# A change to a kernel

A Trainium2 kernel in Tile for eight cores. Each change is traced through the code before it is run; then its result is given, and at the end why.

## The inputs

From the reference program:

~~~python
kernel_name = 'mk_xattn_ffn_d2_seqx_r8_c3dc7c'
~~~

The reference program's inputs, by name, type and shape, before any split over the cores:

~~~text
x: bfloat16 [8, 128, 512]
ctx_4096: bfloat16 [8, 128, 512]
L0_xattn_Wq: bfloat16 [1536, 512]
L0_xattn_Wk: bfloat16 [384, 512]
L0_xattn_Wv: bfloat16 [384, 512]
L0_xattn_Wo: bfloat16 [512, 1536]
L0_ffn_gate_w: bfloat16 [512, 8]
L0_ffn_up_w: bfloat16 [512, 1024]
L0_ffn_down_w: bfloat16 [1024, 512]
L0_ffn_fc1_w: bfloat16 [512, 256]
L0_ffn_fc2_w: bfloat16 [256, 512]
L0_ffn_expert_w: bfloat16 [256, 256]
L0_ffn_ln_gamma: bfloat16 [512]
L0_ffn_ln_beta: bfloat16 [512]
L1_xattn_Wq: bfloat16 [512, 4096]
L1_xattn_bq: bfloat16 [4096]
L1_xattn_Wkv: bfloat16 [512, 2048]
L1_xattn_bkv: bfloat16 [2048]
L1_xattn_Wo: bfloat16 [4096, 512]
L1_xattn_bo: bfloat16 [512]
L1_ffn_W: bfloat16 [512, 512]
L1_ffn_b: bfloat16 [512]
L1_ffn_A: bfloat16 [512, 32]
L1_ffn_Bmat: bfloat16 [32, 512]
L1_ffn_LiMEs: bfloat16 [8, 32]
~~~

## The kernel

This version passes the check below.

~~~python
import concourse.bass as bass
from concourse import mybir
from concourse.libnrt import PhysicalAddress, get_dma_mask_from_physical, logical_to_physical_core_id
from concourse.masks import make_identity
ACT = mybir.ActivationFunctionType
ALU = mybir.AluOpType
AX = mybir.AxisListType
BF = mybir.dt.bfloat16
F32 = mybir.dt.float32
ALLC = ("core_a", "core_b", "hbm")
def input_shard_spec():
    return {
        "x": (ALLC, None, None),
        "ctx_4096": (ALLC, None, None),
    }
PIECES = [(c, slice(64 * h, 64 * h + 64)) for c in range(2) for h in range(2)]
ORDER0 = """
    q0@P qe0@D q1@P s0a@P qe1@A s0b@P m0a@D v1@P m0b@D e0a@A s1a@P v0@P ve1@D e0b@A m1a@D q2@P e1a@A s1b@P
    qe2@A t0@P m1b@D ve0@A s2a@P s2b@P e1b@A m2a@D q3@P pT0@D e2a@A m2b@D pv0@P qe3@A t1@P e2b@A rc0@D o0@D
    s3a@P bc1@P pT1@A m3a@D s3b@P t2@P m3b@D e3a@A pv1@P pT2@D ot0@P bc0@P e3b@A oT0@D bt@P pv2@P rc1@D o1@D
    btc@A bce0@A t3@P rc2@D bce1@A ot1@P pT3@D wo0@P oT1@A o2@D pv3@P ot2@P rc3@D wo1@P oT2@A o3@D ot3@P
    wo2@P oT3@A wo3@P
""".split()
ORDER1 = """
    q0@P k1f@A dg@P at@P k1e@A rsb@D q1@P xm@D ate@A qr0@D q2@P bce2@A qe0@D qr1@D qe2@A s0@P q3@P m0@D qe1@G
    e0@A s2@P qe3@D q4@P m2@D rc0@D s3@P e2@A qe4@D n0@G s1@P q5@P m3@D m1@D e3@A s4@P rc2@D q6@P qe5@D m4@D
    n2@G e1@A t0@P rc3@D s5@P qe6@D q7@P pT0@D n3@D e4@A pv0@P s6@P rc1@D qe7@D n1@G t2@P t3@P pT2@D o0@A s7@P
    rc4@D m5@D pv2@P pT3@A wo0a@P n4@D o2@A pv3@P wo0b@P e5@A o3@D t1@P t4@P m6@D wo2a@P e6@A rc5@D pT1@D wo2b@P
    n5@G pT4@D pal@P pv1@P m7@D pv4@P wo3b@P o1@A rc6@D n6@D wo3a@P e7@A wo1b@P wale@D t5@P t6@P o4@A pT5@D
    wo1a@P rc7@D pT6@D pv5@P n7@D wo4a@P o5@A pv6@P t7@P o6@D wo5a@P pT7@A wo4b@P pv7@P wo5b@P o7@A wo6b@P
    wo7b@P wo6a@P wo7a@P
""".split()
RAW = (0, 1)
def route(src, dst):
    a, b = logical_to_physical_core_id(src), logical_to_physical_core_id(dst)
    to = PhysicalAddress.from_phys(b, node_id=0)
    return to.rid, to.pnc, get_dma_mask_from_physical(a, b)
def send_to(cc, arm, dst, out_ap, in_ap, sem):
    rid, pnc, mask = route(arm.logical, dst)
    cc.remote_dma(out_ap, in_ap, remote_sem=sem, pid=pnc, routing_id=rid, dma_engine_mask=mask)
def send_out(tc, cc, allf, fin):
    for arm in tc.SwitchCoreId(engines=[mybir.EngineType.Pool], n=128):
        rank = arm.logical % 8
        first = arm.logical - rank
        for n, (c, rows) in enumerate(PIECES):
            if rank:
                send_to(cc, arm, first, allf[n][rows, rank - 1, :], fin[rows, 256 * c:256 * c + 256], cc.sems[1 + n])
            else:
                cc.wait_inc(cc.sems[1 + n], sum(bin(route(first + r, first)[2]).count("1") for r in range(1, 8)),
                            acquire=[allf[n][rows, :, :]])
def kernel(tc, ins, outs):
    nc = tc.nc
    out = outs[0]
    P = 128
    with (
        tc.sbuf_pool(name="w", bufs=1) as wp,
        tc.sbuf_pool(name="st", bufs=2) as st,
        tc.sbuf_pool(name="rot", bufs=2) as rot,
        tc.psum_pool(name="pmm", bufs=2) as pmm,
        tc.psum_pool(name="psc", bufs=3) as psc,
        tc.psum_pool(name="ptp", bufs=2) as ptp,
        tc.psum_pool(name="pacc", bufs=1) as pacc,
    ):
        ones_sq = wp.tile([P, P], BF, name="ones_sq")
        nc.vector.memset(ones_sq[:], 1.0)
        ones_row = ones_sq[0:1, :]
        ones_col = ones_sq[:, 0:1]
        zero = wp.tile([P, 512], BF, name="zero")
        nc.vector.memset(zero[:], 0.0)
        ident = wp.tile([P, P], BF, name="ident")
        eps = wp.tile([P, 1], F32, name="eps")
        nc.vector.memset(eps[:], 1e-5)
        def load(name, shape, src, eng=nc.sync, **kw):
            t = wp.tile(shape, BF, name=name, **kw)
            eng.dma_start(out=t[:], in_=src)
            return t
        def loadT(name, shape, srcs, eng=nc.sync, **kw):
            t = wp.tile(shape, BF, name=name, **kw)
            at = 0
            for src in srcs:
                n = src.shape[0]
                eng.dma_start_transpose(out=t[:, :, at:at + n], in_=src)
                at += n
            return t
        x_in = load("x_in", [P, 512], ins["x"][0, :, :])
        nc.scalar.preload_act_table_set("natural_log_exp_and_others")
        wkT = loadT("wkT", [P, 4, 384], [ins["L0_xattn_Wk"][:, :]], tag="wkT")
        hT = wp.tile([P, 4, P], BF, name="hT")
        ctxT = wp.tile([P, 4, P], BF, name="ctxT")
        nc.sync.dma_start_transpose(out=ctxT[:], in_=ins["ctx_4096"][0, :, :])
        wqT = []
        for g in range(4):
            wqT.append(loadT(f"wqT{g}", [P, 4, 384], [ins["L0_xattn_Wq"][384 * g:384 * g + 384, :]], tag=f"a{g}",
                             eng=nc.sync))
            if g == 1:
                wvT = loadT("wvT", [P, 4, 384], [ins["L0_xattn_Wv"][:, :]], tag="wvT")
        woT = loadT("woT", [P, 12, 512], [ins["L0_xattn_Wo"][:, :]], tag="woT")
        wkv_src = ins["L1_xattn_Wkv"][:, :].rearrange("(k p) e -> p k e", p=P)
        wv1 = load("wv1", [P, 4, 1024], wkv_src[:, :, 1024:2048])
        gate_w = wp.tile([P, 4, 8], BF, name="gate_w")
        fc1_w = load("fc1_w", [P, 4, 256], ins["L0_ffn_fc1_w"][:, :].rearrange("(k p) e -> p k e", p=P))
        up_w = load("up_w", [P, 4, 1024], ins["L0_ffn_up_w"][:, :].rearrange("(k p) e -> p k e", p=P), tag="half0")
        exp_w = wp.tile([P, 2, 256], BF, name="exp_w")
        brow = wp.tile([48, P], BF, name="brow")
        vrows = wp.tile([1, 3, 512], BF, name="vrows")
        beta = wp.tile([P, 512], BF, name="beta")
        gamma = wp.tile([P, 512], BF, name="gamma")
        b_bc = wp.tile([P, 512], BF, name="b_bc")
        down_w = load("down_w", [P, 8, 512], ins["L0_ffn_down_w"][:, :].rearrange("(k p) e -> p k e", p=P), tag="half1")
        fc2_w = load("fc2_w", [P, 2, 512], ins["L0_ffn_fc2_w"][:, :].rearrange("(k p) e -> p k e", p=P))
        wk1 = wp.tile([P, 4, 1024], BF, name="wk1")
        for h in range(2):
            nc.sync.dma_start(out=wk1[:, :, 512 * h:512 * h + 512], in_=wkv_src[:, :, 512 * h:512 * h + 512])
        bo_row = load("bo_row", [1, 512], ins["L1_xattn_bo"][:].rearrange("(o d) -> o d", o=1))
        wq1_src = ins["L1_xattn_Wq"][:, :].rearrange("(k p) e -> p k e", p=P)
        wo1_src = ins["L1_xattn_Wo"][:, :].rearrange("(h p) e -> p h e", p=P)
        wq1, wo1 = [], []
        def load_wo1(h):
            wo1.append(load(f"wo1_{h}", [P, 8, 512], wo1_src[:, 8 * h:8 * h + 8, :], tag="woT" if h == 3 else f"wo1_{h}"))
        for g in range(8):
            wq1.append(load(f"wq1_{g}", [P, 4, 512], wq1_src[:, :, 512 * g:512 * g + 512]))
            if g == 1:
                a_w = load("a_w", [P, 4, 32], ins["L1_ffn_A"][:, :].rearrange("(k p) r -> p k r", p=P))
                w16T = wp.tile([P, 4, 16], BF, name="w16T")
                nc.sync.dma_start_transpose(out=w16T[:], in_=ins["L1_ffn_W"][0:16, :])
                limT = load("limT", [32, 8], ins["L1_ffn_LiMEs"][:, :].rearrange("e r -> r e"))
        for h in range(4):
            wo1.append(wp.tile([P, 8, 512], BF, name=f"wo1_{h}", tag="woT" if h == 3 else f"wo1_{h}"))
            for i in range(2):
                rows = slice(4 * i, 4 * i + 4)
                nc.sync.dma_start(out=wo1[h][:, rows, :], in_=wo1_src[:, 8 * h + 4 * i:8 * h + 4 * i + 4, :])
        wT = loadT("wT", [P, 4, 512], [ins["L1_ffn_W"][:, :]])
        lcol = load("lcol", [P, 2], ins["L1_ffn_LiMEs"][:, :].rearrange("(h e) r -> (e r) h", h=2))
        b4 = wp.tile([P, 512], BF, name="b4")
        for i in range(4):
            nc.sync.dma_start(out=b4[32 * i:32 * i + 32, :], in_=ins["L1_ffn_Bmat"][:, :])
        def vcopy(dst, src):
            nc.vector.tensor_copy(dst, src)
        def scopy(dst, src):
            nc.scalar.copy(dst, src)
        def lnstats(src, eps=eps):
            stats = st.tile([P, 6], F32, name="stats", tag="stats")
            nc.vector.bn_stats(stats[:], src)
            return lnfinish(stats, eps)
        def lnfinish(stats, eps):
            mv = st.tile([P, 2], F32, name="mv", tag="mv")
            nc.vector.bn_aggr(mv[:], stats[:].rearrange("p c s -> p (c s)") if len(stats.shape) == 3 else stats[:])
            rstd = st.tile([P, 1], F32, name="rstd", tag="rstd")
            nc.scalar.activation(rstd[:], mv[:, 1:2], ACT.Ln, bias=eps[:], scale=1.0)
            nc.scalar.activation(rstd[:], rstd[:], ACT.Exp, scale=-0.5)
            return mv, rstd
        def layernorm(src):
            mv, rstd = lnstats(src)
            xn = st.tile([P, 512], BF, name="xn", tag="xn")
            nc.vector.tensor_scalar(xn[:], src, mv[:, 0:1], rstd[:], ALU.subtract, ALU.mult)
            return xn
        def transpose4(dst, src):
            tp = ptp.tile([P, 8, P], BF, name="tp", tag="tp")
            for k in range(4):
                nc.tensor.transpose(tp[:, k, :], src[:, k * P:(k + 1) * P], ident[:])
            vcopy(dst[:], tp[:, 0:4, :])
        def transpose_halves(dst, src):
            for i in range(2):
                tp = ptp.tile([P, 8, P], BF, name="tp", tag="tp")
                for k in range(2):
                    nc.tensor.transpose(tp[:, k, :], src[:, (2 * i + k) * P:(2 * i + k + 1) * P], ident[:])
                (vcopy if i else scopy)(dst[:, 2 * i:2 * i + 2, :], tp[:, 0:2, :])
        def mmtile():
            return pmm.tile([P, 512], F32, name="mm", tag="mm")
        halves = []
        allf = []
        def keep_warm(n):
            for _ in range(n):
                ps = mmtile()
                nc.tensor.matmul(ps[:], lhsT=ones_sq[:], rhs=zero[:], start=True, stop=True)
        def emit():
            sel = wp.tile([P, 64, 2], BF, name="sel")
            mask = wp.tile([P, 1], F32, name="mask")
            bm = wp.tile([P, 16], F32, name="bm")
            bmh = wp.tile([P, 8], F32, name="bmh")
            mbias = wp.tile([P, 1], F32, name="mbias")
            odd = ident[:].rearrange("p (a t) -> p a t", t=2)[:, :, 1:2]
            make_identity(nc, ident[:])
            keep_warm(8)
            vaug = wp.tile([P, 2, 4, 97], BF, name="vaug")
            nc.gpsimd.memset(vaug[:, :, :, 96:97], 1.0)
            nc.gpsimd.dma_start(out=exp_w[:], in_=ins["L0_ffn_expert_w"][:, :].rearrange("(k p) e -> p k e", p=P))
            nc.gpsimd.dma_start(out=gate_w[:], in_=ins["L0_ffn_gate_w"][:, :].rearrange("(k p) e -> p k e", p=P))
            twos = wp.tile([2, 2, P], BF, name="twos")
            nc.gpsimd.tensor_scalar(twos[:], ident[0:2, 0:2].unsqueeze(2).to_broadcast([2, 2, P]), 2.0, None, ALU.mult)
            kT = wp.tile([96, 4, 256], BF, name="kT")
            mv, rstd = lnstats(x_in[:])
            xn0 = st.tile([P, 512], BF, name="xn", tag="xn")
            for i in range(2):
                half = slice(256 * i, 256 * i + 256)
                nc.vector.tensor_scalar(xn0[:, half], x_in[:, half], mv[:, 0:1], rstd[:], ALU.subtract, ALU.mult)
            acc0 = pacc.tile([P, 512], F32, name="acc", tag="acc")
            nc.tensor.matmul(acc0[:], lhsT=ident[:], rhs=x_in[:], start=True, stop=False)
            transpose_halves(hT, xn0)
            kps = [psc.tile([P, 512], F32, name="sc", tag="sc") for _ in range(2)]
            for c, src in enumerate((ctxT, hT)):
                for g2 in range(2):
                    for i in range(2):
                        for k in range(4):
                            nc.tensor.matmul(kps[g2][0:96, 256 * c + i * P:256 * c + i * P + P],
                                             lhsT=wkT[:, k, (2 * g2 + i) * 96:(2 * g2 + i) * 96 + 96], rhs=src[:, k, :],
                                             start=(k == 0), stop=(k == 3))
            for g2 in range(2):
                nc.scalar.mul(kT[:, 2 * g2:2 * g2 + 2, :].rearrange("p g (c t) -> p c g t", c=2),
                              kps[g2][0:96, :].rearrange("p (c g t) -> p c g t", c=2, g=2), 96 ** -0.5)
            d = [dict() for _ in range(4)]
            first_last = {"wo": 0}
            for i, name in enumerate(("L0_ffn_ln_beta", "L0_ffn_ln_gamma", "L1_ffn_b")):
                nc.gpsimd.dma_start(out=vrows[:, i, :], in_=ins[name][:].rearrange("(o d) -> o d", o=1))
            nc.gpsimd.dma_start(out=brow[0:32, :], in_=ins["L1_xattn_bq"][:].rearrange("(h d) -> h d", d=P))
            nc.gpsimd.dma_start(out=brow[32:48, :], in_=ins["L1_xattn_bkv"][:].rearrange("(h d) -> h d", d=P))
            def copy_on(eng):
                return scopy if eng == "A" else vcopy
            def q_(g, eng):
                ps = mmtile()
                for i in range(4):
                    for k in range(4):
                        nc.tensor.matmul(ps[0:96, i * P:(i + 1) * P], lhsT=wqT[g][:, k, i * 96:i * 96 + 96],
                                         rhs=hT[:, k, :], start=(k == 0), stop=(k == 3))
                d[g]["qps"] = ps
            def qe_(g, eng):
                qT = rot.tile([96, 4, P], BF, name="qT", tag="A", bufs=8)
                copy_on(eng)(qT[:], d[g]["qps"][0:96, :].rearrange("p (g s) -> p g s", g=4))
                d[g]["q"] = qT
            def v_(c, eng):
                ps = mmtile()
                for k in range(4):
                    nc.tensor.matmul(ps[:, 0:384], lhsT=(ctxT, hT)[c][:, k, :], rhs=wvT[:, k, :],
                                     start=(k == 0), stop=(k == 3))
                d[c]["vps"] = ps
            def ve_(c, eng):
                copy_on(eng)(vaug[:, c, :, 0:96], d[c]["vps"][:, 0:384].rearrange("p (g d) -> p g d", g=4))
            def s_(g, eng, h):
                sc = psc.tile([P, 512], F32, name="sc", tag="sc")
                for i in range(2):
                    nc.tensor.matmul(sc[:, i * 256:i * 256 + 256], lhsT=d[g]["q"][:, 2 * h + i, :],
                                     rhs=kT[:, g, :], start=True, stop=True)
                d[g]["sc", h] = sc
            def m_(g, eng, h):
                nm = rot.tile([P, 2], F32, name="nm", tag="nm", bufs=8)
                nc.vector.tensor_reduce(nm[:], d[g]["sc", h][:].rearrange("p (h s) -> p h s", h=2),
                                        AX.X, ALU.max, negate=True)
                d[g]["nm", h] = nm
            def e_(g, eng, h):
                if h == 0:
                    d[g]["p"] = rot.tile([P, 4, 256], BF, name="pr0", tag="B", bufs=4)
                for i in range(2):
                    nc.scalar.activation(d[g]["p"][:, 2 * h + i, :], d[g]["sc", h][:, i * 256:i * 256 + 256], ACT.Exp,
                                         bias=d[g]["nm", h][:, i:i + 1])
            def t_(g, eng):
                tp = ptp.tile([P, 8, P], BF, name="tp", tag="tp")
                for j in range(4):
                    for c in range(2):
                        nc.tensor.transpose(tp[:, 2 * j + c, :], d[g]["p"][:, j, c * P:(c + 1) * P], ident[:])
                d[g]["tp"] = tp
            def pT_(g, eng):
                pT = rot.tile([P, 8, P], BF, name="pT", tag="C", bufs=3)
                copy_on(eng)(pT[:], d[g]["tp"][:])
                d[g]["pT"] = pT
            def pv_(g, eng):
                po = mmtile()
                pov = po[:, 0:388].rearrange("p (h d) -> p h d", h=4)
                for j in range(4):
                    for c in range(2):
                        nc.tensor.matmul(pov[:, j, :], lhsT=d[g]["pT"][:, 2 * j + c, :], rhs=vaug[:, c, g, :],
                                         start=(c == 0), stop=(c == 1))
                d[g]["po"] = pov
            def rc_(g, eng):
                rs = rot.tile([P, 4, 1], F32, name="rs", tag="rs", bufs=4)
                nc.vector.reciprocal(rs[:], d[g]["po"][:, :, 96:97])
                d[g]["rs"] = rs
            def o_(g, eng):
                o_sb = rot.tile([P, 4, 96], BF, name="o_sb", tag="D", bufs=4)
                nc.vector.tensor_tensor(o_sb[:], d[g]["po"][:, :, 0:96], d[g]["rs"][:].to_broadcast([P, 4, 96]), ALU.mult)
                d[g]["o"] = o_sb
            def ot_(g, eng):
                of = d[g]["o"][:].rearrange("p h d -> p (h d)")
                tp = ptp.tile([P, 8, P], BF, name="tp", tag="tp")
                for i in range(3):
                    nc.tensor.transpose(tp[:, i, :], of[:, i * P:(i + 1) * P], ident[:])
                d[g]["otp"] = tp
            def oT_(g, eng):
                oT = rot.tile([P, 3, P], BF, name="oT", tag="E", bufs=5)
                copy_on(eng)(oT[:], d[g]["otp"][:, 0:3, :])
                d[g]["oT"] = oT
            def wo_(g, eng):
                first_last["wo"] += 1
                for i in range(3):
                    b = 3 * g + i
                    nc.tensor.matmul(acc0[:], lhsT=d[g]["oT"][:, i, :], rhs=woT[:, b, :], start=False,
                                     stop=(first_last["wo"] == 4 and i == 2))
            def bt_(_, eng):
                d[0]["btp"] = ptp.tile([P, 8, P], BF, name="tp", tag="tp")
                nc.tensor.transpose(d[0]["btp"][:, 0, 0:48], brow[:], ident[0:48, 0:48])
            def btc_(_, eng):
                scopy(bT[:], d[0]["btp"][:, 0, 0:48])
            def bc_(i, eng):
                d[i]["bc"] = psc.tile([P, 512], F32, name="sc", tag="sc")
                nc.tensor.matmul(d[i]["bc"][:], lhsT=ones_row, rhs=vrows[:, i, :], start=True, stop=True)
            def bce_(i, eng):
                scopy((beta, gamma, b_bc)[i][:], d[i]["bc"][:])
            def run(order, ops):
                for token in order:
                    name, eng = token.split("@")
                    op = name.rstrip("0123456789ab")
                    rest = name[len(op):]
                    if name in ops:
                        op, rest = name, ""
                    half = (rest[-1] == "b",) if rest and rest[-1] in "ab" else ()
                    rest = rest.rstrip("ab")
                    ops[op](int(rest or 0), eng, *half)
            k1T = wp.tile([P, 8, P], BF, name="k1T")
            bT = wp.tile([P, 48], F32, name="bT")
            bks = wp.tile([P, 8], F32, name="bks")
            v1 = wp.tile([P, 1024], BF, name="v1")
            def k1mm(g2):
                ps = psc.tile([P, 512], F32, name="sc", tag="sc")
                for i in range(4):
                    g = 4 * g2 + i
                    for k in range(4):
                        nc.tensor.matmul(ps[:, i * P:(i + 1) * P], lhsT=wk1[:, k, g * P:(g + 1) * P],
                                         rhs=ctxT[:, k, :], start=(k == 0), stop=(k == 3))
                def evac():
                    for i in range(4):
                        g = 4 * g2 + i
                        nc.scalar.activation(k1T[:, g, :], ps[:, i * P:(i + 1) * P], ACT.Identity,
                                             bias=bks[:, g:g + 1], scale=128 ** -0.5)
                return evac
            def v1mm(j):
                ps = psc.tile([P, 512], F32, name="sc", tag="sc")
                for k in range(4):
                    nc.tensor.matmul(ps[:], lhsT=ctxT[:, k, :], rhs=wv1[:, k, 512 * j:512 * j + 512],
                                     start=(k == 0), stop=(k == 3))
                return lambda: scopy(v1[:, 512 * j:512 * j + 512], ps[:])
            run(ORDER0, dict(q=q_, qe=qe_, v=v_, ve=ve_, s=s_, m=m_, e=e_, t=t_, pT=pT_, pv=pv_, rc=rc_, o=o_, ot=ot_,
                             oT=oT_, wo=wo_, bt=bt_, btc=btc_, bc=bc_, bce=bce_))
            xr1 = wp.tile([P, 512], BF, name="xr1")
            mean1 = st.tile([P, 1], F32, name="mean1", tag="mean1")
            nc.scalar.activation(xr1[:], acc0[:], ACT.Copy, scale=1.0 / 512, accum_out=mean1[:])
            for i in range(2):
                half = slice(256 * i, 256 * i + 256)
                nc.vector.tensor_scalar(xr1[:, half], acc0[:, half], mean1[:], None, ALU.subtract)
            v1mm(0)()
            ps1 = psc.tile([P, 512], F32, name="sc", tag="sc")
            def v1part(k):
                nc.tensor.matmul(ps1[:], lhsT=ctxT[:, k, :], rhs=wv1[:, k, 512:1024], start=(k == 0), stop=(k == 3))
            x1T = wp.tile([P, 4, P], BF, name="x1T")
            tps = [ptp.tile([P, 8, P], BF, name="tp", tag="tp") for _ in range(2)]
            for i in range(2):
                v1part(i)
                for k in range(2):
                    nc.tensor.transpose(tps[i][:, k, :], xr1[:, (2 * i + k) * P:(2 * i + k + 1) * P], ident[:])
                (vcopy if i else scopy)(x1T[:, 2 * i:2 * i + 2, :], tps[i][:, 0:2, :])
            v1part(2)
            stats = st.tile([P, 6], F32, name="stats", tag="stats")
            nc.vector.bn_stats(stats[:], acc0[:])
            xb = wp.tile([P, 512], F32, name="xb", tag="wkT")
            v1e = lambda: scopy(v1[:, 512:1024], ps1[:])
            sxb = wp.tile([P, 1], F32, name="sxb")
            nc.vector.scalar_tensor_tensor(xb[:], acc0[:], 1.0, beta[:], ALU.mult, ALU.add, accum_out=sxb[:])
            mv = st.tile([P, 2], F32, name="mv", tag="mv")
            nc.vector.bn_aggr(mv[:], stats[:])
            nc.vector.tensor_scalar(bks[:], bT[:, 32:40], 128 ** -0.5, None, ALU.mult)
            eps1 = wp.tile([P, 1], F32, name="eps1")
            psl = psc.tile([P, 512], F32, name="sc", tag="sc")
            for k in range(4):
                for l in range(2):
                    nc.tensor.matmul(psl[:, l * P:(l + 1) * P], lhsT=fc1_w[:, k, l * P:(l + 1) * P],
                                     rhs=x1T[:, k, :], start=(k == 0 and l == 0), stop=(k == 3 and l == 1))
            psg = psc.tile([P, 512], F32, name="sc", tag="sc")
            for k in range(4):
                nc.tensor.matmul(psg[:, 0:8], lhsT=x1T[:, k, :], rhs=gate_w[:, k, :], start=(k == 0),
                                 stop=(k == 3))
            xl = wp.tile([P, 2, P], BF, name="xl")
            vcopy(xl[:], psl[:, 0:256].rearrange("p (l t) -> p l t", l=2))
            nc.vector.tensor_scalar(mv[:, 1:2], mv[:, 1:2], 1e-5, None, ALU.add)
            nc.vector.scalar_tensor_tensor(eps1[:], mv[:, 1:2], 1e-5, mv[:, 1:2], ALU.mult, ALU.mult)
            top = st.tile([P, 8], F32, name="top", tag="top")
            nc.vector.max(top[:], psg[:, 0:8])
            rw = st.tile([P, 1], F32, name="rw", tag="rw")
            nc.vector.tensor_tensor(rw[:], top[:, 0:1], top[:, 1:2], ALU.add)
            drw = wp.tile([P, P], BF, name="drw")
            nc.vector.tensor_scalar(drw[:], ident[:], rw[:], None, ALU.mult)
            hf = wp.tile([P, 8, P], BF, name="hf", tag="wvT")
            for u in range(2):
                ps = mmtile()
                for i in range(4):
                    ib = 4 * u + i
                    for k in range(4):
                        nc.tensor.matmul(ps[:, i * P:(i + 1) * P], lhsT=up_w[:, k, ib * P:(ib + 1) * P],
                                         rhs=x1T[:, k, :], start=(k == 0), stop=(k == 3))
                hr = rot.tile([P, 4, P], BF, name="hr", tag="D", bufs=4)
                nc.scalar.activation(hr[:], ps[:].rearrange("p (i t) -> p i t", i=4), ACT.Relu)
                nc.vector.tensor_tensor(hf[:, 4 * u:4 * u + 4, :], hr[:], hr[:], ALU.mult)
            psb = psc.tile([P, 512], F32, name="sc", tag="sc")
            nc.tensor.matmul(psb[:, 0:P], lhsT=ones_sq[:], rhs=drw[:], start=True, stop=True)
            rwb = wp.tile([P, P], F32, name="rwb")
            scopy(rwb[:], psb[:, 0:P])
            pse = psc.tile([P, 512], F32, name="sc", tag="sc")
            for m in range(2):
                for l in range(2):
                    nc.tensor.matmul(pse[:, m * P:(m + 1) * P], lhsT=exp_w[:, l, m * P:(m + 1) * P], rhs=xl[:, l, :],
                                     start=(l == 0), stop=(l == 1))
            v1part(3)
            acc1 = [pacc.tile([P, 512], F32, name="acc", tag="acc"), mmtile()]
            def down(c, ibs):
                for ib in ibs:
                    nc.tensor.matmul(acc1[c][:, 0:256], lhsT=hf[:, ib, :], rhs=down_w[:, ib, 256 * c:256 * c + 256],
                                     start=(ib == 0), stop=False)
            down(0, range(4))
            down(1, range(4))
            el = wp.tile([P, 2, P], BF, name="el")
            nc.vector.tensor_tensor(el[:], pse[:, 0:256].rearrange("p (l t) -> p l t", l=2),
                                    rwb[:].unsqueeze(1).to_broadcast([P, 2, P]), ALU.mult)
            v1e()
            nc.vector.tensor_copy(sel[:], odd.to_broadcast([P, 64, 2]))
            nc.vector.tensor_reduce(mask[:], odd.rearrange("p a t -> p (a t)"), AX.X, ALU.max)
            nc.vector.tensor_scalar(mbias[:], mask[:], 200.0, -200.0, ALU.mult, ALU.add)
            nc.vector.tensor_scalar(bm[:], mask[:].to_broadcast([P, 16]), -1e-6, 1e-6, ALU.mult, ALU.add)
            stats = st.tile([P, 2, 6], F32, name="stats2", tag="stats2")
            for c in range(2):
                down(c, range(4, 8))
                for m in range(2):
                    nc.tensor.matmul(acc1[c][:, 0:256], lhsT=el[:, m, :], rhs=fc2_w[:, m, 256 * c:256 * c + 256],
                                     start=False, stop=(m == 1))
                nc.vector.bn_stats(stats[:, c, :], acc1[c][:, 0:256])
            mv, rstd = lnfinish(stats, eps1)
            yc = wp.tile([P, 512], F32, name="yc", tag="a0")
            x2 = wp.tile([P, 512], F32, name="x2")
            syc = wp.tile([P, 2], F32, name="syc")
            mean2 = wp.tile([P, 1], F32, name="mean2")
            xn2 = st.tile([P, 512], BF, name="xn", tag="xn")
            hc = [slice(0, 256), slice(256, 512)]
            for c in range(2):
                nc.vector.scalar_tensor_tensor(yc[:, hc[c]], acc1[c][:, 0:256], mv[:, 0:1], gamma[:, hc[c]], ALU.subtract,
                                               ALU.mult, accum_out=syc[:, c:c + 1])
            nc.scalar.activation(mean2[:], syc[:, 0:1], ACT.Identity, scale=rstd[:], bias=sxb[:])
            nc.scalar.activation(mean2[:], syc[:, 1:2], ACT.Identity, scale=rstd[:], bias=mean2[:])
            nc.vector.scalar_tensor_tensor(x2[:, hc[0]], yc[:, hc[0]], rstd[:], xb[:, hc[0]], ALU.mult, ALU.add)
            nc.vector.scalar_tensor_tensor(x2[:, hc[1]], yc[:, hc[1]], rstd[:], xb[:, hc[1]], ALU.mult, ALU.add)
            for c in range(2):
                nc.scalar.activation(xn2[:, hc[c]], x2[:, hc[c]], ACT.Identity, scale=-512.0, bias=mean2[:])
            stats = st.tile([P, 2, 6], F32, name="stats2", tag="stats2")
            for c in range(2):
                nc.vector.bn_stats(stats[:, c, :], x2[:, hc[c]])
            k1_evac0 = k1mm(0)
            k1_evac1 = k1mm(1)
            acc2 = pacc.tile([P, 512], F32, name="acc", tag="acc")
            nc.tensor.matmul(acc2[:], lhsT=ones_row, rhs=bo_row[:], start=True, stop=False)
            bc_(2, "P")
            wal = wp.tile([P, 4, 16], BF, name="wal")
            aT = wp.tile([32, 4, P], BF, name="aT")
            xcT = wp.tile([P, 4, P], BF, name="xcT")
            xn2T = wp.tile([P, 4, P], BF, name="xn2T")
            x2b = wp.tile([P, 512], F32, name="x2b", tag="a1")
            rstdb = wp.tile([P, P], F32, name="rstdb")
            drs = wp.tile([P, P], BF, name="drs")
            tps = [ptp.tile([P, 8, P], BF, name="tp", tag="tp") for _ in range(2)]
            for i in range(2):
                if i:
                    mv, rstd = lnfinish(stats, eps)
                for k in range(2):
                    nc.tensor.transpose(tps[i][:, k, :], xn2[:, (2 * i + k) * P:(2 * i + k + 1) * P], ident[:])
                (vcopy if i else scopy)(xcT[:, 2 * i:2 * i + 2, :], tps[i][:, 0:2, :])
            a4t = wp.tile([P, 4, 4, 32], BF, name="a4t")
            nc.gpsimd.tensor_copy(a4t[:], a_w[:].unsqueeze(2).to_broadcast([P, 4, 4, 32]))
            a4 = [a4t[:, k, :, :].rearrange("p e r -> p (e r)") for k in range(4)]
            nc.gpsimd.tensor_copy(wal[:, :, 0:8], w16T[:, :, 0:8])
            for c in range(2):
                halves.append(wp.tile([P, 7, 256], BF, name=f"allf{c}", tag=f"half{c}"))
            allf.extend(halves[c] for c, _ in PIECES)
            nc.vector.tensor_scalar(drs[:], ident[:], rstd[:], -1.0 / 512, ALU.mult, ALU.mult)
            mmat = wp.tile([P, 2, 512], BF, name="mmat", tag="a2")
            e = [dict() for _ in range(8)]
            first_last["wo"] = 0
            def dg(_, eng):
                d[0]["dg"] = ptp.tile([P, 512], F32, name="tpf", tag="tp")
                nc.tensor.matmul(d[0]["dg"][:, 0:P], lhsT=ones_sq[:], rhs=drs[:], start=True, stop=True)
            def rsb(_, eng):
                copy_on(eng)(rstdb[:], d[0]["dg"][:, 0:P])
            def xm(_, eng):
                (nc.gpsimd if eng == "G" else nc.vector).tensor_tensor(xn2T[:], xcT[:], rstdb[:].unsqueeze(1).to_broadcast([P, 4, P]), ALU.mult)
            def at(_, eng):
                d[0]["at"] = ptp.tile([P, 8, P], BF, name="tp", tag="tp")
                for k in range(4):
                    nc.tensor.transpose(d[0]["at"][0:32, k, :], a_w[:, k, :], ident[:])
            def ate(_, eng):
                copy_on(eng)(aT[:], d[0]["at"][0:32, 0:4, :])
            def pal(_, eng):
                d[0]["pal"] = ptp.tile([P, 512], F32, name="tpf", tag="tp")
                for k in range(4):
                    nc.tensor.matmul(d[0]["pal"][:, 8 * k:8 * k + 8], lhsT=aT[:, k, :], rhs=limT[:], start=True, stop=True)
            def wale(_, eng):
                copy_on(eng)(wal[:, :, 8:16], d[0]["pal"][:, 0:32].rearrange("p (k e) -> p k e", k=4))
                nc.gpsimd.tensor_tensor(x2b[:], x2[:], b_bc[:], ALU.add)
                nc.gpsimd.tensor_scalar(bmh[:], b_bc[:, 0:8], mask[:], None, ALU.mult)
                nc.gpsimd.tensor_tensor(bm[:, 0:8], bm[:, 0:8], bmh[:], ALU.add)
                for c in range(2):
                    nc.gpsimd.memset(halves[c][:], 0.0)
            def qr1(g, eng):
                ps = e[g]["qps"]
                e[g]["qr"] = rot.tile([P, 4, P], BF, name="qr", tag="qr")
                nc.vector.tensor_tensor(e[g]["qr"][:], ps[:].rearrange("p (h t) -> p h t", h=4),
                                        rstdb[:].unsqueeze(1).to_broadcast([P, 4, P]), ALU.mult)
            def k1f(_, eng):
                k1_evac0()
            def k1e(_, eng):
                k1_evac1()
            def q1(g, eng):
                ps = psc.tile([P, 512], F32, name="sc", tag="sc") if g in (2, 3) else mmtile()
                for n in range(16):
                        i, k = (n % 4, n // 4) if g in RAW else (n // 4, n % 4)
                        nc.tensor.matmul(ps[:, i * P:(i + 1) * P], lhsT=wq1[g][:, k, i * P:(i + 1) * P],
                                         rhs=(xcT if g in RAW else xn2T)[:, k, :], start=(n == 0 if g in RAW else k == 0),
                                         stop=(n == 15 if g in RAW else k == 3))
                e[g]["qps"] = ps
            def qe1(g, eng):
                q = rot.tile([P, 4, P], BF, name="q1", tag="A", bufs=8)
                ps = e[g]["qps"]
                if g in RAW:
                    qr = e[g]["qr"]
                    if eng == "G":
                        nc.gpsimd.tensor_tensor(q[:], qr[:], bT[:, 4 * g:4 * g + 4].unsqueeze(2).to_broadcast([P, 4, P]),
                                                ALU.add)
                    elif eng == "A":
                        for i in range(4):
                            nc.scalar.activation(q[:, i, :], qr[:, i, :], ACT.Identity, bias=bT[:, 4 * g + i:4 * g + i + 1])
                    else:
                        for i in range(4):
                            nc.vector.tensor_scalar(q[:, i, :], qr[:, i, :], bT[:, 4 * g + i:4 * g + i + 1], None, ALU.add)
                elif eng == "A":
                    for i in range(4):
                        nc.scalar.activation(q[:, i, :], ps[:, i * P:(i + 1) * P], ACT.Identity,
                                             bias=bT[:, 4 * g + i:4 * g + i + 1])
                else:
                    nc.vector.tensor_tensor(q[:], ps[:].rearrange("p (h t) -> p h t", h=4),
                                            bT[:, 4 * g:4 * g + 4].unsqueeze(2).to_broadcast([P, 4, P]), ALU.add)
                e[g]["q"] = q
            def s1(g, eng):
                sc = psc.tile([P, 512], F32, name="sc", tag="sc")
                for i in range(4):
                    nc.tensor.matmul(sc[:, i * P:(i + 1) * P], lhsT=e[g]["q"][:, i, :], rhs=k1T[:, g, :],
                                     start=True, stop=True)
                e[g]["sc"] = sc
            def m1(g, eng):
                nm = rot.tile([P, 4], F32, name="nm1", tag="nm1", bufs=8)
                nc.vector.tensor_reduce(nm[:], e[g]["sc"][:].rearrange("p (h s) -> p h s", h=4), AX.X, ALU.max,
                                        negate=True)
                e[g]["nm"] = nm
            def e1(g, eng):
                pr = rot.tile([P, 4, P], BF, name="pr1", tag="B", bufs=4)
                sm = rot.tile([P, 4], F32, name="sm", tag="sm", bufs=8)
                for i in range(4):
                    nc.scalar.activation(pr[:, i, :], e[g]["sc"][:, i * P:(i + 1) * P], ACT.Exp,
                                         bias=e[g]["nm"][:, i:i + 1], accum_out=sm[:, i:i + 1])
                e[g]["p"], e[g]["s"] = pr, sm
            def rc1(g, eng):
                nc.vector.reciprocal(e[g]["s"][:], e[g]["s"][:])
            def n1(g, eng):
                pn = rot.tile([P, 4, P], BF, name="pn", tag="D", bufs=4)
                for i in range(4):
                    (nc.gpsimd if eng == "G" else nc.vector).tensor_scalar(pn[:, i, :], e[g]["p"][:, i, :], e[g]["s"][:, i:i + 1], None, ALU.mult)
                e[g]["n"] = pn
            def t1(g, eng):
                tp = ptp.tile([P, 8, P], BF, name="tp", tag="tp")
                for i in range(4):
                    nc.tensor.transpose(tp[:, i, :], e[g]["n"][:, i, :], ident[:])
                e[g]["tp"] = tp
            def pT1(g, eng):
                pT = rot.tile([P, 512], BF, name="pT1", tag="C", bufs=3)
                copy_on(eng)(pT[:], e[g]["tp"][:, 0:4, :].rearrange("p a b -> p (a b)"))
                e[g]["pT"] = pT
            def pv1(g, eng):
                po = mmtile()
                nc.tensor.matmul(po[:], lhsT=v1[:, g * P:(g + 1) * P], rhs=e[g]["pT"][:], start=True, stop=True)
                e[g]["po"] = po
            def o1(g, eng):
                o = rot.tile([P, 4, P], BF, name="o1T", tag="E", bufs=5)
                src = e[g]["po"][:].rearrange("p (h t) -> p h t", h=4)
                if eng == "A":
                    nc.scalar.activation(o[:], src, ACT.Identity, bias=bT[:, 40 + g:41 + g])
                else:
                    nc.vector.tensor_scalar(o[:], src, bT[:, 40 + g:41 + g], None, ALU.add)
                e[g]["o"] = o
            def wo1mm(g, eng, half):
                for i in range(2):
                    first_last["wo"] += 1
                    h = 4 * g + 2 * half + i
                    nc.tensor.matmul(acc2[:], lhsT=e[g]["o"][:, 2 * half + i, :], rhs=wo1[h // 8][:, h % 8, :],
                                     start=False, stop=(first_last["wo"] == 32))
            run(ORDER1, dict(q=q1, qe=qe1, s=s1, m=m1, e=e1, rc=rc1, n=n1, t=t1, pT=pT1, pv=pv1, o=o1, wo=wo1mm,
                             qr=qr1, dg=dg, rsb=rsb, xm=xm, at=at, ate=ate, pal=pal, wale=wale, k1f=k1f, k1e=k1e, bce=bce_))
            return x2, x2b, acc2, mmat, wal, sel, mbias, bm, a4, twos
        every = wp.tile([2, 8, 1], BF, name="every")
        def ffn1(cc, x2, x2b, acc2, mmat, wal, sel, mbias, bm, a4, twos):
            def tile32(shape, name, dt=F32):
                return wp.tile(shape, dt, name=name)
            def sctile():
                return psc.tile([P, 512], F32, name="sc", tag="sc")
            xr3 = wp.tile([P, 512], BF, name="xr3")
            x3T = wp.tile([P, 4, P], BF, name="x3T")
            cs_a = wp.tile([1, P], BF, name="cs_a")
            csb = wp.tile([P, 16], F32, name="csb")
            cs_w = wp.tile([1, 512], BF, name="cs_w")
            cs = sctile()
            for k in range(4):
                nc.tensor.matmul(cs[0:1, 64:64 + P], lhsT=ones_col, rhs=a4[k], start=(k == 0), stop=(k == 3))
            for k in range(4):
                nc.tensor.matmul(cs[:, 256:272], lhsT=ones_sq[:], rhs=wal[:, k, :], start=(k == 0), stop=(k == 3))
            nc.scalar.mul(cs_a[:], cs[0:1, 64:64 + P], -1.0 / 512)
            nc.scalar.mul(csb[:], cs[:, 256:272], -1.0)
            tps = [ptp.tile([P, 8, P], BF, name="tp", tag="tp") for _ in range(2)]
            for i in range(2):
                nc.vector.tensor_tensor(xr3[:, 256 * i:256 * i + 256], acc2[:, 256 * i:256 * i + 256],
                                        x2[:, 256 * i:256 * i + 256], ALU.add)
                for k in range(2):
                    nc.tensor.transpose(tps[i][:, k, :], xr3[:, (2 * i + k) * P:(2 * i + k + 1) * P], ident[:])
                scopy(x3T[:, 2 * i:2 * i + 2, :], tps[i][:, 0:2, :])
            keep_warm(1)
            stats = st.tile([P, 6], F32, name="stats", tag="stats")
            nc.vector.bn_stats(stats[:], xr3[:])
            mv = st.tile([P, 2], F32, name="mv", tag="mv")
            nc.vector.bn_aggr(mv[:], stats[:])
            nm3 = wp.tile([1, P], BF, name="nm3r")
            r = tile32([P, 1], "r3")
            rm = tile32([P, 1], "rm")
            nc.scalar.activation(r[:], mv[:, 1:2], ACT.Ln, bias=eps[:], scale=1.0)
            nc.scalar.activation(rm[:], r[:], ACT.Exp, scale=-0.5, bias=mbias[:])
            nc.scalar.activation(r[:], r[:], ACT.Exp, scale=-0.5)
            pa = sctile()
            for k in range(4):
                nc.tensor.matmul(pa[:, 0:16], lhsT=x3T[:, k, :], rhs=wal[:, k, :], start=(k == 0), stop=(k == 3))
            keep_warm(1)
            ps = sctile()
            for k in range(4):
                nc.tensor.matmul(ps[0:1, 0:P], lhsT=ones_col, rhs=x3T[:, k, :], start=(k == 0), stop=(k == 3))
            hd = tile32([P, 16], "hd")
            nc.vector.scalar_tensor_tensor(hd[:], csb[:], mv[:, 0:1], pa[:, 0:16], ALU.mult, ALU.add)
            nc.vector.scalar_tensor_tensor(hd[:], hd[:], rm[:], bm[:], ALU.mult, ALU.add)
            keep_warm(2)
            mx = tile32([P, 2], "mx", BF)
            nc.vector.tensor_reduce(mx[:], hd[:].rearrange("p (a e) -> p a e", a=2), AX.X, ALU.max,
                                    apply_absolute_value=True)
            pt = ptp.tile([P, 8, P], BF, name="tp", tag="tp")
            nc.tensor.transpose(pt[0:2, 0, :], mx[:], ident[:])
            mine = tile32([2, 1], "mine", BF)
            nc.vector.tensor_reduce(mine[:], pt[0:2, 0, :], AX.X, ALU.max)
            inc = cc.remote_dma_broadcast_einops(every[:], mine[:], remote_sem=cc.sems[0], repeat="R p f -> S p R f")
            cc.wait_inc(cc.sems[0], inc, acquire=[every[:]])
            pe = tile32([P, 9], "pe")
            th = tile32([P, 9], "th")
            nc.vector.memset(th[:, 8:9], 1.0)
            nc.scalar.preload_act_table_set("exp_and_others")
            vcopy(nm3[:], ps[0:1, 0:P])
            pz = mmtile()
            for k in range(4):
                nc.tensor.matmul(pz[:, 0:P], lhsT=a4[k], rhs=x3T[:, k, :], start=(k == 0), stop=False)
            pcw = sctile()
            for k in range(4):
                nc.tensor.matmul(pcw[0:1, :], lhsT=ones_col, rhs=wT[:, k, :], start=(k == 0), stop=(k == 3))
            nc.tensor.matmul(pz[:, 0:P], lhsT=cs_a[:], rhs=nm3[:], start=False, stop=True)
            zr = tile32([P, P], "zr")
            nc.scalar.mul(zr[:], pz[:, 0:P], 16.0)
            nc.scalar.mul(cs_w[:], pcw[0:1, :], -1.0 / 512)
            l2 = tile32([P, 2], "l2")
            nc.vector.tensor_copy(l2[:], lcol[:])
            for h in range(2):
                nc.vector.tensor_scalar(mmat[:, h, :], b4[:], l2[:, h:h + 1], None, ALU.mult)
            x3b = wp.tile([P, 512], F32, name="x3b", tag="a3")
            nc.vector.tensor_tensor(x3b[:], acc2[:], x2b[:], ALU.add)
            pb = mmtile()
            for a in range(2):
                nc.tensor.matmul(pb[:, 8 * a:8 * a + 8], lhsT=twos[:, a, :], rhs=every[:].rearrange("p r f -> p (r f)"),
                                 start=True, stop=True)
            acc3 = sctile()
            for k in range(4):
                nc.tensor.matmul(acc3[:], lhsT=x3T[:, k, :], rhs=wT[:, k, :], start=(k == 0), stop=False)
            nc.tensor.matmul(acc3[:], lhsT=nm3[:], rhs=cs_w[:], start=False, stop=True)
            keep_warm(4)
            g2 = tile32([P, 2], "g2")
            nc.vector.tensor_reduce(g2[:], pb[:, 0:16].rearrange("p (f r) -> p f r", r=8), AX.X, ALU.max)
            nc.vector.reciprocal(g2[:], g2[:])
            lgt = tile32([P, 8], "lgt")
            nc.vector.tensor_scalar(lgt[:], hd[:, 0:8], g2[:, 0:1], None, ALU.mult)
            nc.vector.scalar_tensor_tensor(lgt[:], hd[:, 8:16], g2[:, 1:2], lgt[:], ALU.mult, ALU.add)
            nmx = tile32([P, 1], "nmx")
            nc.vector.tensor_reduce(nmx[:], lgt[:], AX.X, ALU.max, negate=True)
            hr3 = wp.tile([P, 512], F32, name="hr3")
            x3h = wp.tile([P, 512], F32, name="x3h")
            def x3half(c):
                cols = slice(256 * c, 256 * c + 256)
                nc.scalar.activation(hr3[:, cols], acc3[:, cols], ACT.Copy, scale=r[:])
                nc.gpsimd.tensor_tensor(x3h[:, cols], hr3[:, cols], x3b[:, cols], ALU.add)
            s8 = tile32([P, 1], "s8")
            nc.scalar.activation(pe[:, 0:8], lgt[:], ACT.Exp, bias=nmx[:], accum_out=s8[:])
            tk = tile32([P, 8], "tk")
            nc.vector.max(tk[:], pe[:, 0:8])
            rs8 = tile32([P, 1], "rs8")
            nc.vector.reciprocal(rs8[:], s8[:])
            sg = tile32([P, 8], "sg")
            nc.vector.tensor_scalar(sg[:], pe[:, 0:8], tk[:, 1:2], rs8[:], ALU.subtract, ALU.mult)
            nc.vector.tensor_scalar(pe[:, 8:9], s8[:], 1e-9, None, ALU.mult)
            x3half(0)
            nc.scalar.activation(th[:, 0:8], sg[:], ACT.Tanh)
            x3half(1)
            wb = wp.tile([P, 9, 32], BF, name="wb")
            ws = tile32([P, 2], "ws")
            for h, es in enumerate((slice(0, 4), slice(4, 9))):
                n = es.stop - es.start
                nc.vector.scalar_tensor_tensor(wb[:, es, :], th[:, es].unsqueeze(2).to_broadcast([P, n, 32]), 1.0,
                                               pe[:, es].unsqueeze(2).to_broadcast([P, n, 32]), ALU.add, ALU.mult,
                                               accum_out=ws[:, h:h + 1])
            self_ = sel[:].rearrange("p a t -> p (a t)")
            pws = [mmtile(), mmtile()]
            for h in range(2):
                nc.tensor.matmul(pws[h][:, 0:P], lhsT=wb[:, 4 * h:4 * h + 4, :].rearrange("p e r -> p (e r)"),
                                 rhs=self_, start=True, stop=True)
            zm = wp.tile([P, 2, P], BF, name="zm")
            fin = wp.tile([P, 512], BF, name="fin")
            wr = wp.tile([P, 1], BF, name="wr")
            for h in range(2):
                nc.vector.tensor_tensor(zm[:, h, :], pws[h][:, 0:P], zr[:], ALU.mult)
                if h == 0:
                    nc.vector.tensor_tensor(ws[:, 0:1], ws[:, 0:1], ws[:, 1:2], ALU.add)
            with nc.allow_low_precision(reason="moved by a bf16 matmul"):
                nc.vector.reciprocal(wr[:], ws[:, 0:1])
            pq = sctile()
            acc4s = [sctile(), sctile()]
            for h in range(2):
                nc.tensor.matmul(acc4s[0][:, 0:256], lhsT=zm[:, h, :], rhs=mmat[:, h, 0:256], start=(h == 0), stop=(h == 1))
            nc.tensor.matmul(pq[:, 0:1], lhsT=self_, rhs=wr[:], start=True, stop=True)
            rq = tile32([P, 1], "rq")
            nc.vector.tensor_tensor(rq[:], pq[:, 0:1], r[:], ALU.mult)
            for c in range(2):
                cols = slice(256 * c, 256 * c + 256)
                acc4 = acc4s[c]
                for h in range(2 if c else 0):
                    nc.tensor.matmul(acc4[:, 0:256], lhsT=zm[:, h, :], rhs=mmat[:, h, cols], start=(h == 0),
                                     stop=(h == 1))
                nc.vector.scalar_tensor_tensor(fin[:, cols], acc4[:, 0:256], rq[:], x3h[:, cols], ALU.mult, ALU.add)
            return fin
        engines = {mybir.EngineType.PE, mybir.EngineType.Activation, mybir.EngineType.DVE, mybir.EngineType.Pool}
        with tc.manual_schedule(engines=engines):
            made = emit()
            with tc.collective(replica_groups=[list(range(8))], shared_outs=[every[:]] + [allf[n][p[1], :, :] for n, p in enumerate(PIECES)], sems=5) as cc:
                fin = ffn1(cc, *made)
                send_out(tc, cc, allf, fin)
        nc.sync.dma_start(out=out[0, :, :], in_=fin[:])
        for n, (c, rows) in enumerate(PIECES):
            (nc.scalar if n % 2 else nc.sync).dma_start(
                out=out[1:8, rows, 256 * c:256 * c + 256].rearrange("r p f -> p r f"), in_=allf[n][rows, :, :])
~~~

## The check

Each version is built for the chip and then run in the instruction-level simulator with its race detector on. The run must end, and the outputs must be finite and agree with the reference within bounds. A version can fail by a data race, a semaphore race, a deadlock, NaN or inf, wrong values, a read of memory that it has not written, or a refusal by the build. The simulator fills memory that was never written with NaN and refuses most reads of bytes that still belong to an earlier tile. Tile gives a tile its slot at its first write; tiles of one tag take their slots in the order in which the code first writes them, while other ready work may be reordered; a deadlock over slots is found when the kernel is built.

## Change 1, to the kernel above

~~~diff
--- before.py
+++ after.py
@@ -83,11 +83,11 @@
                 at += n
             return t
         x_in = load("x_in", [P, 512], ins["x"][0, :, :])
+        ctx_in = load("ctx_in", [P, 512], ins["ctx_4096"][0, :, :], eng=nc.scalar)
         nc.scalar.preload_act_table_set("natural_log_exp_and_others")
         wkT = loadT("wkT", [P, 4, 384], [ins["L0_xattn_Wk"][:, :]], tag="wkT")
         hT = wp.tile([P, 4, P], BF, name="hT")
         ctxT = wp.tile([P, 4, P], BF, name="ctxT")
-        nc.sync.dma_start_transpose(out=ctxT[:], in_=ins["ctx_4096"][0, :, :])
         wqT = []
         for g in range(4):
             wqT.append(loadT(f"wqT{g}", [P, 4, 384], [ins["L0_xattn_Wq"][384 * g:384 * g + 384, :]], tag=f"a{g}",
@@ -181,35 +181,40 @@
             mbias = wp.tile([P, 1], F32, name="mbias")
             odd = ident[:].rearrange("p (a t) -> p a t", t=2)[:, :, 1:2]
             make_identity(nc, ident[:])
-            keep_warm(8)
+            keep_warm(6)
             vaug = wp.tile([P, 2, 4, 97], BF, name="vaug")
             nc.gpsimd.memset(vaug[:, :, :, 96:97], 1.0)
-            nc.gpsimd.dma_start(out=exp_w[:], in_=ins["L0_ffn_expert_w"][:, :].rearrange("(k p) e -> p k e", p=P))
-            nc.gpsimd.dma_start(out=gate_w[:], in_=ins["L0_ffn_gate_w"][:, :].rearrange("(k p) e -> p k e", p=P))
             twos = wp.tile([2, 2, P], BF, name="twos")
             nc.gpsimd.tensor_scalar(twos[:], ident[0:2, 0:2].unsqueeze(2).to_broadcast([2, 2, P]), 2.0, None, ALU.mult)
             kT = wp.tile([96, 4, 256], BF, name="kT")
             mv, rstd = lnstats(x_in[:])
+            transpose4(ctxT, ctx_in)
             xn0 = st.tile([P, 512], BF, name="xn", tag="xn")
             for i in range(2):
                 half = slice(256 * i, 256 * i + 256)
                 nc.vector.tensor_scalar(xn0[:, half], x_in[:, half], mv[:, 0:1], rstd[:], ALU.subtract, ALU.mult)
             acc0 = pacc.tile([P, 512], F32, name="acc", tag="acc")
             nc.tensor.matmul(acc0[:], lhsT=ident[:], rhs=x_in[:], start=True, stop=False)
+            kps = [psc.tile([P, 512], F32, name="sc", tag="sc") for _ in range(2)]
+            def kproj(c, g2):
+                for i in range(2):
+                    for k in range(4):
+                        nc.tensor.matmul(kps[g2][0:96, 256 * c + i * P:256 * c + i * P + P],
+                                         lhsT=wkT[:, k, (2 * g2 + i) * 96:(2 * g2 + i) * 96 + 96],
+                                         rhs=(ctxT, hT)[c][:, k, :], start=(k == 0), stop=(k == 3))
+            kproj(0, 0)
             transpose_halves(hT, xn0)
-            kps = [psc.tile([P, 512], F32, name="sc", tag="sc") for _ in range(2)]
-            for c, src in enumerate((ctxT, hT)):
-                for g2 in range(2):
-                    for i in range(2):
-                        for k in range(4):
-                            nc.tensor.matmul(kps[g2][0:96, 256 * c + i * P:256 * c + i * P + P],
-                                             lhsT=wkT[:, k, (2 * g2 + i) * 96:(2 * g2 + i) * 96 + 96], rhs=src[:, k, :],
-                                             start=(k == 0), stop=(k == 3))
+            kproj(0, 1)
+            kproj(1, 0)
+            kproj(1, 1)
             for g2 in range(2):
                 nc.scalar.mul(kT[:, 2 * g2:2 * g2 + 2, :].rearrange("p g (c t) -> p c g t", c=2),
                               kps[g2][0:96, :].rearrange("p (c g t) -> p c g t", c=2, g=2), 96 ** -0.5)
             d = [dict() for _ in range(4)]
             first_last = {"wo": 0}
+            nc.gpsimd.tensor_copy(sel[:, 0:1, 0:1], hT[:, 0:1, 0:1])
+            nc.gpsimd.dma_start(out=exp_w[:], in_=ins["L0_ffn_expert_w"][:, :].rearrange("(k p) e -> p k e", p=P))
+            nc.gpsimd.dma_start(out=gate_w[:], in_=ins["L0_ffn_gate_w"][:, :].rearrange("(k p) e -> p k e", p=P))
             for i, name in enumerate(("L0_ffn_ln_beta", "L0_ffn_ln_gamma", "L1_ffn_b")):
                 nc.gpsimd.dma_start(out=vrows[:, i, :], in_=ins[name][:].rearrange("(o d) -> o d", o=1))
             nc.gpsimd.dma_start(out=brow[0:32, :], in_=ins["L1_xattn_bq"][:].rearrange("(h d) -> h d", d=P))
~~~

### Trace

1. Hunks in order.
   - Loads: a new tile `ctx_in` [128, 512] BF in pool `w` (own tag, 1 slot, 1024 bytes per partition) is filled on `nc.scalar`. The crossbar transpose of `ctx_4096` into `ctxT` is removed.
   - Warm-up: `keep_warm(8)` becomes `keep_warm(6)` (pool `pmm`, tag mm).
   - Pool engine: the loads of `exp_w` and `gate_w` move below the `kT` evacuation.
   - `transpose4(ctxT, ctx_in)` is added after `lnstats` (pool `ptp`, tag tp).
   - K projection: the `kps` loops become `kproj(c, g2)`. `kproj(0, 0)` runs before the `hT` transposes, the other three after.
   - Pool engine: `nc.gpsimd.tensor_copy(sel[:, 0:1, 0:1], hT[:, 0:1, 0:1])` is added ahead of the moved loads.

2. `ctx_in` and its writer. `load` makes `t = wp.tile(shape, BF, name=name, **kw)` and runs `eng.dma_start(out=t[:], in_=src)`. Source `ins["ctx_4096"][0, :, :]` must be 128 × 512, because the removed transpose filled `ctxT` [128, 4, 128] from it. The transfer has no cast and no transpose, so the ACT queue is legal. All 512 columns of all 128 rows are written before the first read, with the tile dependency supplying the semaphore.

3. Space. One KiB is added, so how near is the total? Bytes per partition, each tile rounded to 32, each tag at its largest member.
   - Pool `w`, top level with `ctx_in`: constants 1568; `x_in`, `ctx_in` 2048; wkT 3072; `hT`, `ctxT` 2048; a0..a3 12288; wvT 3072; woT 12288; `wv1` 8192; `gate_w` 64; `fc1_w` 2048; half0 8192; `exp_w` 1024; `brow` 256; `vrows` 3072; `beta`, `gamma`, `b_bc` 3072; half1 8192; `fc2_w` 2048; `wk1` 8192; `bo_row` 1024; `wq1` 32768; `a_w`, `w16T`, `limT` 416; `wo1_0..2` 24576; `wT` 4096; `lcol` 32; `b4` 1024. Sum 144672.
   - `emit` and `every`: 256 + 160 + 1568 + 512 + 2048 + 2048 + 224 + 2048 + 2048 + 64 + 1536 + 2048 + 64 + 128 + 3072 + 768 + 1024 + 32 = 19648 more, 164320 so far. The lines for `xl`, `drw`, `rwb`, `el` need a second look.

4. Correction: those four are 512 + 256 + 512 + 512 = 1792, not 1536. `emit` with `every` is therefore 19904, giving 164576. `ffn1`: `xr3`, `x3T` 2048; `cs_a`, `csb`, `cs_w` 1344; `nm3r` 256; `zr` 512; `hr3`, `x3h` 4096; `wb` 576; `zm` 512; `fin` 1024; `hd` 64; `pe`, `th` 128; fifteen small tiles of 32, 480. That is 11040, so pool `w` is 175616.
   - `rot`: A 8192, B 8192, C 6144, D 4096, E 5120, qr 2048, small tags 896. Sum 34688.
   - `st`: xn 2048, six small tags 384, stats2 128. Sum 2560.
   - Total 212864. The Trainium skill's SBUF page leaves about 208 KiB, which is 212992, after the descriptor scratch. The printed tiles fit with 128 bytes spare. Helper allocations outside the printed lines, if any, are not visible. This is narrow but the printed sum closes it.

5. The new transposes. `transpose4` runs `nc.tensor.transpose(tp[:, k, :], src[:, k * P:(k + 1) * P], ident[:])` for k = 0..3, all BF, into a 2 KiB tile, one bank. Trip 0 takes columns 0:128, trip 2 takes 256:384, trip 3 takes 384:512. Is the layout the old one? Slice k holds row p = context feature 128k + p, column = token, which is the same `[p, k, t]` as the removed DMA wrote and as `wkT[:, k, ...]` contracts. Each output is 128 two-byte elements at offset 256k, aligned pairs, so the transpose write rule of the PSUM page holds. `vcopy(dst[:], tp[:, 0:4, :])` is a DVE PSUM read with SBUF output, shapes equal.

6. `ident` before the transposes: `make_identity(nc, ident[:])` precedes them in program order. `ctxT` now has its sole writer in `vcopy`; its readers are `kproj(0, *)`, `v_(0)`, `k1mm`, `v1mm` and `v1part`, all traced after it.

7. Tag tp has 2 slots. Order of first writes: the ctx tile (slot 0), `transpose_halves` i=0 (slot 1), i=1 (slot 0 again). Can slot 0 stay held? Its last reader is the DVE `vcopy`, which comes before the `xn0` scaling in DVE order, and that scaling feeds i=1. The release does not depend on i=1.

8. Cycles under `manual_schedule`. PE: warm-up, ctx transposes, the `acc0` matmul, `kproj(0, 0)`, halves, remaining projections. DVE: statistics, `ctxT` copy, two `xn0` halves, `hT` second half. ACT: Ln, Exp, `hT` first half, `kT`. The first new PE step waits only on `ident` and `ctx_in`; `kproj(0, 0)` waits on `ctxT` and the `wkT` DMA, neither of which waits on anything later in PE. No loop appears. The ACT DMA is traced before the table preload and waits on nothing.

9. PSUM groups in `kps`. `kproj(0, 0)` writes columns 0:128 and 128:256 of `kps[0]`, `kproj(0, 1)` the same of `kps[1]`, `kproj(1, 0)` columns 256:384 and 384:512 of `kps[0]`, `kproj(1, 1)` those of `kps[1]`. Does a later `start` damage an earlier sum? It clears bits over the bank, but each k = 0..3 run finishes before the next starts, and only bits, not data, are cleared. The transposes between them use `ptp` banks. `acc0` stays open alone in its own bank. All 512 columns on 96 partitions exist before `nc.scalar.mul`. The tag sc takes two of three slots, in the same order as before.

10. The Pool copy. `hT[:, 0:1, 0:1]` was written by the ACT half (`dst[:, 0:2, :]`). Both operands are SBUF BF of shape [128, 1, 1], so no PSUM reaches GpSimd. `sel` gets its slot early, in a tag of its own. `nc.vector.tensor_copy(sel[:], odd.to_broadcast([P, 64, 2]))` later overwrites all 128 columns; Tile tracks that write-after-write, so the junk value never reaches the matmuls that use `self_`.

11. Moved loads. `exp_w` is first read at `pse`, `gate_w` at `psg`, both after `run(ORDER0, ...)`. Pool waits on `hT`, whose producers need nothing from the delayed loads. `vaug` and `twos` are issued before the wait, `vrows` and `brow` after it, and their readers `bc_` and `bt_` sit in ORDER0, or after it for `bc_(2, "P")`, under tracked dependencies.

12. `keep_warm(6)`: six mm tiles whose results nobody reads, so the two-slot rotation only shortens. The removed DMA transpose leaves the remaining crossbar transposes on SP alone, hence no second transposing stream.

13. Weighing. No race, order cycle, unwritten read or layout error follows from the changed lines. The riskiest new access is the `ctxT` write by `transpose4`, closed by `vcopy(dst[:], tp[:, 0:4, :])` covering all four slices before `kproj(0, 0)`. The remaining doubt is step 4, where only 128 bytes are left. The forecast is a pass, with a build refusal for space as the main alternative.

Verdict before the run: it passes the check (chance of passing: 77 in 100).

### Result

The version was refused by the build.

~~~text
ValueError: Not enough space for pool "rot" with 33.875 kb per partition, max_allocated=0 in MemoryType.SB. There was 33.84375 kb per partition left
Pool allocated at kernel.py:81
~~~

## Trying a fix

The message gives pool "rot" a need of 33.875 KiB, 34688 bytes, which is step 4's sum for it, against 33.84375 KiB, 34656 bytes, left behind pools "w" and "st". It is short by 32 bytes. Step 4's sums, 175616 and 2560 in 212992, would leave 34816, so 160 bytes lie outside the printed count, likely in helpers or reservations. The change set this off by giving `ctx_in` 1024 bytes of its own in "w"; before it 35680 were left. A repair has to free at least 32 bytes. `ctx_in` is dead after the four transposes in `transpose4`, while `xr1`, also [P, 512] BF, is first written after ORDER0. One tag for both returns 1024 bytes, keeps the load and its four transposes, and needs no smaller `bufs`.

~~~diff
--- before.py
+++ after.py
@@ -84,5 +84,5 @@
             return t
         x_in = load("x_in", [P, 512], ins["x"][0, :, :])
-        ctx_in = load("ctx_in", [P, 512], ins["ctx_4096"][0, :, :], eng=nc.scalar)
+        ctx_in = load("ctx_in", [P, 512], ins["ctx_4096"][0, :, :], eng=nc.scalar, tag="ctx_in")
         nc.scalar.preload_act_table_set("natural_log_exp_and_others")
         wkT = loadT("wkT", [P, 4, 384], [ins["L0_xattn_Wk"][:, :]], tag="wkT")
@@ -345,5 +345,5 @@
             run(ORDER0, dict(q=q_, qe=qe_, v=v_, ve=ve_, s=s_, m=m_, e=e_, t=t_, pT=pT_, pv=pv_, rc=rc_, o=o_, ot=ot_,
                              oT=oT_, wo=wo_, bt=bt_, btc=btc_, bc=bc_, bce=bce_))
-            xr1 = wp.tile([P, 512], BF, name="xr1")
+            xr1 = wp.tile([P, 512], BF, name="xr1", tag="ctx_in")
             mean1 = st.tile([P, 1], F32, name="mean1", tag="mean1")
             nc.scalar.activation(xr1[:], acc0[:], ACT.Copy, scale=1.0 / 512, accum_out=mean1[:])
~~~

Pool "w" shrinks by 1024 bytes, so 35680 remain for the 34688 of "rot", 992 spare. The new risk is a slot wait: the ACT write of `xr1` waits for the transposes of `ctx_in`, which precede on PE the `acc0` sums that it already reads, so no cycle arises. `ctx_in` has no later reader. A second fault hidden by the refusal could still show, but the order, the PSUM groups and the Pool copy traced above look sound. Chance of passing: 90 in 100.

The patched version passed the check.

The run confirms that sharing the slot of `ctx_in` with `xr1` closes the shortage and that no second fault was hidden; the patched version was not run on a chip. The patch cures the fault and keeps the whole change. It gives up only the freedom to write `xr1` before the last read of `ctx_in`, which `acc0` already ruled out. The try marked its placing of the 160 bytes as likely; the run does not settle it.

## Why change 1 failed

The deciding rule is that each pool must fit in what the pools opened before it leave; it comes from the message, and the slot sizes come from the code. A tile under its own tag in a `bufs=1` pool that stays open to the end, as `w` does, holds its bytes for the whole kernel, however early its last read. Before the change no such tile held the context rows: the crossbar transpose filled `ctxT` straight from DRAM.

On a chip. The build refuses this version, so no program exists and nothing reaches a chip.

The trace in hindsight. Step 4 went wrong in its last sentence, "the printed sum closes it"; its 128 bytes spare were spare only if nothing but the printed tiles drew on 212992. Its tile counts stand, and its sum for `rot` is exact. The assumption was that the printed tiles had all of 212992 to themselves: the Trainium skill's SBUF page gives about 208 KiB usable, the step took that as exact, and it conceded that helper allocations were not visible. A margin of 128 bytes could not close the question.

The printed code showed the risk: one new tile of 1024 bytes turned a margin of 1152, on the same reckoning, into 128. Step 13 kept space as the main alternative but ranked it below a pass.

Step 3's 1536 for `xl`, `drw`, `rwb` and `el` was wrong, and step 4 corrected it to 1792. Steps 5, 9 and 10 hold on the transposes, the PSUM groups and the Pool copy, and the patched version runs that same code.

To carry over. When a change adds an SBUF tile under its own tag to a nearly full kernel, add up all pools in bytes, and do not count a margin of a hundred or so bytes against an approximate limit as a fit. Look for a tile whose life ends early enough to share a tag.
